# A change to a kernel

A Trainium2 kernel in Tile for eight cores. Each change is traced through the code before it is run; then its result is given, and at the end why.

## The inputs

From the reference program:

~~~python
kernel_name = 'mk_sandwich_d1_jaxref_r4_da7661'
~~~

The reference program's inputs, by name, type and shape, before any split over the cores:

~~~text
L0_attn_x: bfloat16 [2, 4096, 256]
L0_attn_ln1_w: bfloat16 [256]
L0_attn_ln1_b: bfloat16 [256]
L0_attn_Wqk: bfloat16 [64, 256]
L0_attn_bqk: bfloat16 [64]
L0_attn_Wv: bfloat16 [512, 256]
L0_attn_bv: bfloat16 [512]
L0_attn_Wg: bfloat16 [512, 256]
L0_attn_bg: bfloat16 [512]
L0_attn_Wo: bfloat16 [256, 512]
L0_attn_bo: bfloat16 [256]
L0_attn_ln2_w: bfloat16 [256]
L0_attn_ln2_b: bfloat16 [256]
L0_attn_gamma: bfloat16 [4, 64]
L0_attn_beta: bfloat16 [4, 64]
L0_attn_pos_emb: bfloat16 [65]
L0_ffn_wg: bfloat16 [32, 256]
L0_ffn_w1: bfloat16 [32, 256, 256]
L0_ffn_w2: bfloat16 [32, 256, 256]
L0_ffn_w3: bfloat16 [32, 256, 256]
L0_ffn_sw1: bfloat16 [256, 256]
L0_ffn_sw2: bfloat16 [256, 256]
L0_ffn_sw3: bfloat16 [256, 256]
~~~

## The kernel

This version passes the check below.

~~~python
import numpy as np
import ml_dtypes
import concourse.bass as bass
import concourse.tile as tile
from concourse import mybir
from concourse.libnrt import PhysicalAddress, get_dma_mask_from_physical, logical_to_physical_core_id
BF = mybir.dt.bfloat16
F16 = mybir.dt.float16
I32 = mybir.dt.int32
U32 = mybir.dt.uint32
F32 = mybir.dt.float32
ACT = mybir.ActivationFunctionType
OP = mybir.AluOpType
AX = mybir.AxisListType
EPS = 1e-5
ALL = [list(range(8))]
CAP = 1280.0
PARTS = [(0, 2), (2, 8)]
BS = [64, 128]
NOV = [15, 23]
UNC = [5, 12]
NST = [32 * b // 128 for b in BS]
NSB = [NST[p] + NOV[p] for p in range(2)]
def input_shard_spec():
    return {"L0_attn_x": ("core_a", ("core_b", "hbm"), None)}
def _consts():
    bf = ml_dtypes.bfloat16
    half = 32
    pos = np.arange(4096, dtype=np.float32)
    inv = (np.float32(10000.0) ** (-np.arange(half, dtype=np.float32) / np.float32(half))).astype(np.float32)
    ang = (pos[None, :] * inv[:, None]).astype(np.float32)
    s, c = np.sin(ang), np.cos(ang)
    cs = np.concatenate([c, c, -s, s], 0)
    i64 = np.eye(64, dtype=np.float32)
    j2 = np.block([[i64, i64], [i64, i64]])
    tri = (np.arange(128)[:, None] < np.arange(128)[None, :]).astype(np.float32)
    oh = np.zeros((65, 128), np.float32)
    for k in range(127):
        oh[min(abs(k - 63), 32), k] = 1.0
    fl = np.zeros((64, 128), np.float32)
    for j in range(128):
        fl[63 - (j % 64), j] = 1.0
    mask = np.full((128, 128), -1e30, np.float32)
    mask[:64, :64] = 0
    mask[64:, 64:] = 0
    fl2 = np.zeros((128, 128), np.float32)
    fl2[:64] = fl
    oh2 = np.zeros((128, 128), np.float32)
    oh2[:65] = oh
    cb = np.concatenate([np.eye(128, dtype=np.float32), j2, tri, fl2, oh2], 1)
    er = np.arange(32, dtype=np.float32)
    sb = [np.tile(np.concatenate([er * b + 1, 32 * b - b - er * b])[None], (128, 1)) for b in BS]
    cf = np.concatenate([np.arange(128, dtype=np.float32)[:, None], mask] + sb, 1)
    nt = PARTS[1][1] - PARTS[1][0]
    rid = ((np.arange(nt)[None, :, None] * 128 + np.arange(128)[:, None, None]) * 4 + np.arange(4)[None, None, :]).astype(np.int32)
    zr = np.zeros((128, 258), np.float16)
    zr[:, 256:258] = np.full((128, 1), 1 << 24, np.int32).view(np.float16)
    return dict(
        cs=cs.astype(bf), cb=cb.astype(bf), cf=cf, rid=rid.reshape(128, nt * 4), zr=zr.view(np.int32),
        lt=(np.arange(8)[None, :] < np.arange(8)[:, None]).astype(np.float32),
    )
def kernel(tc, ins, outs):
    nc = tc.nc
    out = outs[0]
    I = {k.replace("L0_", ""): v for k, v in ins.items()}
    V, S, G, T, Y = nc.vector, nc.scalar, nc.gpsimd, nc.tensor, nc.sync
    con = {k: nc.inline_tensor(v, name="c_" + k) for k, v in _consts().items()}
    from contextlib import ExitStack
    with ExitStack() as es:
        es.enter_context(nc.allow_low_precision(reason="16-bit kernel"))
        es.enter_context(nc.allow_non_contiguous_dma(reason="small vectors"))
        cp = es.enter_context(tc.sbuf_pool(name="cp", bufs=1))
        wk = es.enter_context(tc.sbuf_pool(name="wk", bufs=2))
        ps = es.enter_context(tc.psum_pool(name="ps", bufs=2))
        pm = es.enter_context(tc.psum_pool(name="pm", bufs=5))
        turn = [0, 0]
        def PA():
            turn[0] += 1
            return ps.tile([128, 512], F32, name="pa") if turn[0] % 3 == 0 else pm.tile([128, 512], F32, name="b")
        def PT(dt):
            turn[1] += 1
            if turn[1] % 2:
                return ps.tile([128, 4, 128], dt, name="pt", bufs=1)
            return pm.tile([128, 8, 128], dt, name="b")[:, 0:4]
        aps = es.enter_context(ExitStack())
        ap = aps.enter_context(tc.sbuf_pool(name="ap", bufs=1))
        wns = es.enter_context(ExitStack())
        wnp = wns.enter_context(tc.sbuf_pool(name="wnp", bufs=1))
        def ct(name, shape, dt=BF):
            return cp.tile(shape, dt, name=name)
        def at_(name, shape, dt=BF):
            return ap.tile(shape, dt, name=name)
        def wn_(name, shape, dt=BF):
            return wnp.tile(shape, dt, name=name)
        order = tc.manual_schedule(engines={mybir.EngineType.SP})
        order.__enter__()
        xs = ct("xs", [128, 8, 256])
        xv = I["attn_x"].rearrange("b (t p) d -> p (b t) d", p=128)
        Y.dma_start(out=xs[:, 0:4], in_=xv[:, 0:4])
        S.dma_start(out=xs[:, 4:8], in_=xv[:, 4:8])
        cb = ct("cb", [128, 640])
        Y.dma_start(out=cb[:], in_=con["cb"][:, :])
        ident, j2, tri = cb[:, 0:128], cb[:, 128:256], cb[:, 256:384]
        fl, oh = cb[0:64, 384:512], cb[0:65, 512:640]
        ra = wn_("ra", [8, 128])
        rb = wn_("rb", [9, 128])
        wqk = wn_("wqk", [64, 256])
        G.dma_start(out=wqk[:], in_=I["attn_Wqk"][:, :])
        Y.dma_start(out=ra[0:2], in_=I["attn_ln1_w"].rearrange("(c p) -> c p", p=128))
        Y.dma_start(out=ra[2:4], in_=I["attn_ln1_b"].rearrange("(c p) -> c p", p=128))
        Y.dma_start(out=ra[4:8], in_=I["attn_bg"].rearrange("(c p) -> c p", p=128))
        G.dma_start(out=rb[0:1, 0:64], in_=I["attn_bqk"].rearrange("(o d) -> o d", o=1))
        G.dma_start(out=rb[1:5, 0:64], in_=I["attn_gamma"][:, :])
        G.dma_start(out=rb[5:9, 0:64], in_=I["attn_beta"][:, :])
        wvn = wn_("wvn", [128, 4, 256])
        Y.dma_start(out=wvn[:], in_=I["attn_Wv"].rearrange("(c p) d -> p c d", p=128))
        pid_y = Y.partition_id()
        cs = at_("cs", [128, 1024])
        Y.dma_start(out=cs[:], in_=con["cs"][:, bass.ds((pid_y % 4) * 1024, 1024)])
        wgn = wn_("wgn", [128, 4, 256])
        G.dma_start(out=wgn[:], in_=I["attn_Wg"].rearrange("(c p) d -> p c d", p=128))
        rows = ct("rows", [1, 768])
        G.dma_start(out=rows[:, 0:512], in_=I["attn_bv"].rearrange("(o d) -> o d", o=1))
        pe = wn_("pe", [65, 1])
        Y.dma_start(out=pe[:], in_=I["attn_pos_emb"].rearrange("(p o) -> p o", o=1))
        cf = ct("cf", [128, 257], F32)
        Y.dma_start(out=cf[:], in_=con["cf"][:, :])
        iota, maskt = cf[:, 0:1], cf[:, 1:129]
        base1 = [cf[:, 129:161], cf[:, 193:225]]
        dbase = [cf[:, 161:193], cf[:, 225:257]]
        won = wn_("won", [128, 2, 512])
        G.dma_start(out=won[:], in_=I["attn_Wo"].rearrange("(c p) d -> p c d", p=128))
        wrn = wn_("wrn", [32, 256])
        Y.dma_start(out=wrn[:], in_=I["ffn_wg"][:, :])
        Y.dma_start(out=rows[:, 512:768], in_=I["attn_bo"].rearrange("(o d) -> o d", o=1))
        w2b = ct("w2b", [128, 2, 256])
        G.dma_start(out=w2b[:, 0], in_=I["attn_ln2_w"].rearrange("(o d) -> o d", o=1).broadcast_to([128, 256]))
        G.dma_start(out=w2b[:, 1], in_=I["attn_ln2_b"].rearrange("(o d) -> o d", o=1).broadcast_to([128, 256]))
        ltm = ct("ltm", [128, 8], F32)
        Y.dma_start(out=ltm[:], in_=con["lt"][bass.ds(pid_y, 1), :].broadcast_to([128, 8]))
        nt1 = PARTS[1][1] - PARTS[1][0]
        rid = ct("rid", [128, nt1 * 4], I32)
        Y.dma_start(out=rid[:], in_=con["rid"][:, :])
        zr = ct("zr", [128, 129], I32)
        G.dma_start(out=zr[:], in_=con["zr"][:, :])
        sw13 = ct("sw13", [128, 2, 512])
        sw2 = ct("sw2", [128, 2, 256])
        Y.dma_start(out=sw13[:, :, 0:256], in_=I["ffn_sw1"].rearrange("(c p) h -> p c h", p=128))
        Y.dma_start(out=sw13[:, :, 256:512], in_=I["ffn_sw3"].rearrange("(c p) h -> p c h", p=128))
        Y.dma_start(out=sw2[:], in_=I["ffn_sw2"].rearrange("(c p) h -> p c h", p=128))
        WD = [256, 258]
        xed = [nc.dram_tensor("xe%d" % p, [NSB[p] * 128, WD[p]], F16) for p in range(2)]
        flg = ct("flg", [128, 2], F32)
        flgi = ct("flgi", [1, 2], I32)
        y0d = nc.dram_tensor("y0d", [NSB[0] * 128, 256], BF)
        y1d = nc.dram_tensor("y1d", [nt1 * 512, 256], BF)
        zrh = zr[:].bitcast(F16)
        w13 = ct("w13", [128, 32, 2, 512])
        w2a = ct("w2a", [128, 32, 2, 256])
        def zero(p):
            for r0 in range(0, NSB[p], 4):
                m = min(4, NSB[p] - r0)
                Y.dma_start(out=xed[p][r0 * 128:(r0 + m) * 128, :].rearrange("(a b) d -> a b d", a=128), in_=zrh[:, 0:WD[p]].unsqueeze(1).broadcast_to([128, m, WD[p]]))
        def wload(e0, e1):
            for e in range(e0, e1):
                for nm, dst in (("w1", w13[:, e, :, 0:256]), ("w3", w13[:, e, :, 256:512]), ("w2", w2a[:, e])):
                    Y.dma_start(out=dst, in_=I["ffn_" + nm].rearrange("e (c p) h -> p e c h", p=128)[:, e])
        ones1 = ct("ones1", [1, 128])
        V.memset(ones1[:], 1.0)
        ones = ct("ones", [128, 128])
        V.memset(ones[:], 1.0)
        MAGIC = 8388608.0
        neg32 = ct("neg32", [128, 32], F32)
        V.memset(neg32[:], -MAGIC)
        nbx = ct("nbx", [128, 4, 33], F32)
        V.memset(nbx[:], MAGIC)
        epc = ct("epc", [128, 2], F32)
        V.memset(epc[:, 0:1], EPS)
        V.memset(epc[:, 1:2], EPS * EPS)
        id16 = ct("id16", [128, 128], F16)
        V.tensor_copy(id16[:], ident)
        def rsqrt(dst, src, n, eps_col=0, scale=1.0):
            t = wk.tile([128, 8], F32, name="rs", bufs=4)
            S.activation(t[:, 0:n], src, ACT.Sqrt, bias=epc[:, eps_col:eps_col + 1], scale=scale)
            V.reciprocal(dst, t[:, 0:n])
        def apart(key, inst):
            tc.declare_no_dep(inst.ins, group=key, reason="rows of one scatter group are distinct") if key in grouped else None
            grouped.add(key)
            tc.add_to_no_dep_group(key, inst.ins)
        grouped = set()
        dum = ct("dum", [128, 1], F32)
        def sqrt_table(after):
            S.activation(dum[:], after, ACT.Sqrt, scale=0.0, bias=epc[:, 0:1])
        def stats(src, dst):
            st = wk.tile([128, 6], F32, name="st", bufs=4)
            V.bn_stats(out=st[:], in_=src)
            V.bn_aggr(out=dst, in_=st[:])
        sqrt_table(epc[:, 0:1])
        wz = ct("wz", [128, 512])
        G.memset(wz[:], 0.0)
        for _ in range(3):
            pw = PA()
            for _ in range(4):
                T.matmul(pw[:], lhsT=wz[:, 0:128], rhs=wz[:], start=True, stop=True)
        V.tensor_copy(rb[:, 64:96], rb[:, 32:64])
        V.tensor_copy(rb[:, 96:128], rb[:, 0:32])
        svf = ct("svf", [128, 24], F32)
        pt = PT(BF)
        T.transpose(pt[:, 0, 0:8], ra[:], ident[0:8, 0:8])
        T.transpose(pt[:, 1, 0:9], rb[:], ident[0:9, 0:9])
        V.tensor_copy(svf[:, 0:8], pt[:, 0, 0:8])
        V.tensor_copy(svf[:, 8:17], pt[:, 1, 0:9])
        xn = ct("xn", [128, 8, 256], F16)
        hT = at_("hT", [128, 2, 1024], F16)
        mv = ct("mv", [128, 8, 2], F32)
        r1 = ct("r1", [128, 8], F32)
        for h in range(2):
            for t in range(h * 4, h * 4 + 4):
                stats(xs[:, t], mv[:, t])
            rsqrt(r1[:, h * 4:h * 4 + 4], mv[:, h * 4:h * 4 + 4, 1], 4, 1, 1.0 + EPS)
            for t in range(h * 4, h * 4 + 4):
                V.tensor_scalar(out=xn[:, t], in0=xs[:, t], scalar1=mv[:, t, 0:1], scalar2=r1[:, t:t + 1], op0=OP.subtract, op1=OP.mult)
            for c in range(2):
                pt = PT(F16)
                for j in range(4):
                    T.transpose(pt[:, j], xn[:, h * 4 + j, c * 128:(c + 1) * 128], id16[:])
                V.tensor_scalar(out=hT[:, c, h * 512:(h + 1) * 512], in0=pt.rearrange("p a b -> p (a b)"), scalar1=svf[:, c:c + 1], scalar2=svf[:, 2 + c:3 + c], op0=OP.mult, op1=OP.add)
        S.activation(dum[:], r1[:, 7:8], ACT.Silu, scale=0.0)
        def transpose_to(dst_fn, src_fn, n, npart=128):
            for b0 in range(0, n, 4):
                m = min(4, n - b0)
                pt = PT(BF)
                for j in range(m):
                    T.transpose(pt[:, j, 0:npart], src_fn(b0 + j), ident[0:npart, 0:npart])
                dst_fn(b0, m, pt)
        wqkT = at_("wqkT", [128, 2, 128])
        def qk_evac(b, m, pt):
            V.tensor_copy(wqkT[:, :, 0:64], pt[:, 0:2, 0:64])
            V.tensor_copy(wqkT[:, :, 64:96], pt[:, 0:2, 32:64])
            V.tensor_copy(wqkT[:, :, 96:128], pt[:, 0:2, 0:32])
        transpose_to(qk_evac, lambda j: wqk[:, j * 128:(j + 1) * 128], 2, npart=64)
        wvT = at_("wvT", [128, 2, 512])
        wgT = at_("wgT", [128, 2, 512])
        for nat, dst in ((wvn, wvT), (wgn, wgT)):
            transpose_to(lambda b, m, pt, dst=dst: S.copy(dst[:, b // 4].rearrange("p (c q) -> p c q", c=4), pt),
                         lambda j, nat=nat: nat[:, j % 4, (j // 4) * 128:(j // 4 + 1) * 128], 8)
        woT = at_("woT", [128, 4, 256])
        transpose_to(lambda b, m, pt: S.copy(woT[:, b // 2:b // 2 + 2].rearrange("p e (c q) -> p e c q", c=2), pt.rearrange("p (e c) q -> p e c q", c=2)),
                     lambda j: won[:, j % 2, (j // 2) * 128:(j // 2 + 1) * 128], 8)
        wrT = ct("wrT", [128, 2, 32])
        transpose_to(lambda b, m, pt: V.tensor_copy(wrT[:], pt[:, 0:2, 0:32]), lambda j: wrn[:, j * 128:(j + 1) * 128], 2, npart=32)
        dsc = nc.dram_tensor("posrow", [1, 128], BF)
        pr = PA()
        T.matmul(pr[0:1, 0:128], lhsT=pe[:], rhs=oh, start=True, stop=True)
        prow = at_("prow", [1, 128])
        V.tensor_copy(prow[:], pr[0:1, 0:128])
        G.dma_start(out=dsc[:, :], in_=prow[:])
        hank = at_("hank", [64, 128])
        for h in range(2):
            G.dma_start(out=hank[:, h * 64:(h + 1) * 64], in_=bass.AP(tensor=dsc, offset=0, ap=[[1, 64], [1, 64]]))
        zero(0)
        wload(0, 8)
        zero(1)
        wload(8, 32)
        wns.close()
        ap2 = aps.enter_context(tc.sbuf_pool(name="ap2", bufs=1))
        def ap2_(name, shape, dt=BF):
            return ap2.tile(shape, dt, name=name)
        qk2 = at_("qk2", [128, 1024], F16)
        for h in range(2):
            pq = PA()
            for c in range(2):
                T.matmul(pq[:], lhsT=wqkT[:, c], rhs=hT[:, c, h * 512:(h + 1) * 512], start=c == 0, stop=c == 1)
            S.activation(qk2[:, h * 512:(h + 1) * 512], pq[:], ACT.Silu, bias=svf[:, 8:9])
        hd = {}
        for i in (3, 2, 0, 1):
            t = at_("hd%d" % i, [128, 1024], F16)
            tmp = t
            V.tensor_scalar(out=tmp[:], in0=qk2[:], scalar1=svf[:, 9 + i:10 + i], scalar2=svf[:, 13 + i:14 + i], op0=OP.mult, op1=OP.add)
            V.tensor_tensor(out=t[:], in0=tmp[:], in1=cs[:], op=OP.mult)
            hd[i] = t
        vt = ap2_("vt", [128, 8, 512], F16)
        for t in range(8):
            pv = PA()
            for c in range(2):
                T.matmul(pv[:], lhsT=hT[:, c, t * 128:(t + 1) * 128], rhs=wvT[:, c], start=c == 0, stop=False)
            T.matmul(pv[:], lhsT=ones1[:], rhs=rows[:, 0:512], start=False, stop=True)
            S.activation(vt[:, t], pv[:], ACT.Silu)
        lk = at_("lk", [128, 8, 64], F16)
        pl = PA()
        for t in range(8):
            T.matmul(pl[:, t * 64:(t + 1) * 64], lhsT=hd[3][:, t * 128:(t + 1) * 128], rhs=j2[:, 0:64], start=True, stop=True)
        V.tensor_copy(lk[:].rearrange("p a b -> p (a b)"), pl[:])
        pk = PA()
        for t in range(8):
            T.matmul(pk[0:64], lhsT=lk[:, t], rhs=vt[:, t], start=t == 0, stop=t == 7)
        kvm = at_("kvm", [64, 512], F16)
        V.tensor_scalar(out=kvm[:], in0=pk[0:64], scalar1=1.0 / 4096, scalar2=None, op0=OP.mult)
        kva = ap2_("kva", [64, 8, 512], F16)
        with tc.collective(replica_groups=ALL, shared_outs=[kva[:]], sems=1) as cc:
            inc = cc.remote_dma_broadcast_einops(kva[:], kvm[:], remote_sem=cc.sems[0], repeat="R p f -> S p R f")
            cc.wait_inc(cc.sems[0], inc, acquire=[kva[:]])
        pb = PA()
        T.matmul(pb[:, 0:128], lhsT=fl, rhs=hank[:], start=True, stop=True)
        biasT = at_("biasT", [128, 128], F32)
        V.tensor_tensor(out=biasT[:], in0=pb[:, 0:128], in1=maskt, op=OP.add)
        kk2 = at_("kk2", [128, 1024], F16)
        at = at_("at", [128, 8, 128])
        for h in range(2):
            pkk = PA()
            T.matmul(pkk[:], lhsT=j2, rhs=hd[2][:, h * 512:(h + 1) * 512], start=True, stop=True)
            V.tensor_copy(kk2[:, h * 512:(h + 1) * 512], pkk[:])
        for h in range(2):
            psc = PA()
            for j in range(4):
                t = h * 4 + j
                T.matmul(psc[:, j * 128:(j + 1) * 128], lhsT=kk2[:, t * 128:(t + 1) * 128], rhs=hd[0][:, t * 128:(t + 1) * 128], start=True, stop=True)
            sc = at_("sc%d" % h, [128, 4, 128], F32)
            V.scalar_tensor_tensor(out=sc[:], in0=psc[:].rearrange("p (a b) -> p a b", a=4), scalar=1.0 / 64, in1=biasT[:].unsqueeze(1).broadcast_to([128, 4, 128]), op0=OP.mult, op1=OP.add)
            V.scalar_tensor_tensor(out=at[:, h * 4:h * 4 + 4], in0=sc[:], scalar=0.0, in1=sc[:], op0=OP.max, op1=OP.mult)
        gT = ap2_("gT", [128, 4, 1024], F16)
        for ec in range(4):
            for h in range(2):
                pg = PA()
                for c in range(2):
                    T.matmul(pg[:], lhsT=wgT[:, c, ec * 128:(ec + 1) * 128], rhs=hT[:, c, h * 512:(h + 1) * 512], start=c == 0, stop=c == 1)
                S.activation(gT[:, ec, h * 512:(h + 1) * 512], pg[:], ACT.Silu, bias=svf[:, 4 + ec:5 + ec])
        pks = PA()
        b4 = (T.partition_id() // 4) * 4
        for r in range(4):
            T.matmul(pks[:], lhsT=j2[0:64, :], rhs=kva[:, bass.ds(b4 + r, 1), :].rearrange("p a b -> p (a b)"), start=r == 0, stop=r == 3)
        kvs = at_("kvs", [128, 512], F16)
        V.tensor_copy(kvs[:], pks[:])
        pdT = gT[:].bitcast(BF)
        mvs = ct("mvs", [128, 3, 8, 2], F32)
        rr = ct("rr", [128, 3, 8], F32)
        nm = ct("nm", [128, 3, 8], F32)
        lg = ct("lg", [128, 8, 32], F32)
        ml = ct("ml", [128, 8, 32], F32)
        mk = ct("mk", [128, 8, 32])
        posS = ct("posS", [128, 8, 32], F32)
        sl = ct("sl", [128, 8, 32], F32)
        s8 = ct("s8", [128, 8, 8], F32)
        t8 = ct("t8", [128, 8, 8], F32)
        ix = ct("ix", [128, 8, 4], U32)
        cntp = ct("cntp", [128, 2, 32], F32)
        er = []
        MAGIC = 8388608.0
        def negmr(dst, m, r):
            V.scalar_tensor_tensor(out=dst, in0=m, scalar=-1.0, in1=r, op0=OP.mult, op1=OP.mult)
        x1 = xs[:].bitcast(F16)
        xfT = xn[:].rearrange("p t d -> p (t d)").rearrange("p (c q) -> p c q", c=2)
        xfa = ct("xfa", [128, 2, 256], F16)
        xq1 = ct("xq1", [128, 2, 4, 258], F16)
        xqb = []
        xqs = lambda t: xq1[:, t - 2] if t < 4 else xqb[0][:, t - 4]
        xw = lambda t: xfa[:, t] if t < 2 else xqs(t)[:, 0, 0:256]
        G.tensor_copy(xq1[:, :, :, 256:258].bitcast(I32).rearrange("p t k o -> p (t k o)"), rid[:, 0:8])
        pas = {}
        def attend(h):
            for ec in range(4):
                po = PA() if h == 0 else pm.tile([128, 512], F32, name="b")
                T.matmul(po[:], lhsT=kvs[:, ec * 128:(ec + 1) * 128], rhs=hd[1][:, h * 512:(h + 1) * 512], start=True, stop=False)
                for j in range(4):
                    t = h * 4 + j
                    T.matmul(po[:, j * 128:(j + 1) * 128], lhsT=vt[:, t, ec * 128:(ec + 1) * 128], rhs=at[:, t], start=False, stop=j == 3)
                V.tensor_tensor(out=pdT[:, ec, h * 512:(h + 1) * 512], in0=po[:], in1=gT[:, ec, h * 512:(h + 1) * 512], op=OP.mult)
        def outproj(h):
            pr = ps.tile([128, 512], F32, name="pa") if h < 2 else pm.tile([128, 512], F32, name="b")
            pr = pr[:].rearrange("p (j d) -> p j d", j=2)
            for j in range(2):
                t = h * 2 + j
                for ec in range(4):
                    T.matmul(pr[:, j], lhsT=pdT[:, ec, t * 128:(t + 1) * 128], rhs=woT[:, ec], start=ec == 0, stop=False)
                T.matmul(pr[:, j], lhsT=ones1[:], rhs=rows[:, 512:768], start=False, stop=True)
            pas[h] = pr
        def ln2(h):
            pr = pas[h]
            tl = range(h * 2, h * 2 + 2)
            H = slice(h * 2, h * 2 + 2)
            for j, t in enumerate(tl):
                stats(pr[:, j], mvs[:, 0, t])
            rsqrt(rr[:, 0, H], mvs[:, 0, H, 1], 2)
            negmr(nm[:, 0, H], mvs[:, 0, H, 0], rr[:, 0, H])
            ob = wk.tile([128, 2, 256], F16, name="ob", bufs=4)
            for j, t in enumerate(tl):
                S.activation(ob[:, j], pr[:, j], ACT.Identity, bias=nm[:, 0, t:t + 1], scale=rr[:, 0, t:t + 1])
            return ob
        first = {}
        def order_after(a, b):
            tc.add_manual_dep(a.ins, b.ins.name, mybir.DependencyInfo(mybir.DependencyClass.NoSync, mybir.DependencyReason.DATA))
        def warm(n, name):
            for _ in range(n):
                pw = pm.tile([128, 512], F32, name="b")
                tr = T.matmul(pw[:], lhsT=wz[:, 0:128], rhs=wz[:], start=True, stop=True)
                tc.keep_in_program_order(tr)
        lasts = []
        st8 = {}
        for p in range(2):
            st8[p] = dict(off=base1[p], dcur=dbase[p], cap=None, capn=None, tot=None, ebs=[])
        def chain(h):
            p = 0 if h * 2 < PARTS[0][1] else 1
            ta, tb = h * 2, h * 2 + 2
            pa0, last = PARTS[p][0], tb == PARTS[p][1]
            n = 2
            ob = first[h]
            tl = range(ta, tb)
            H = P = slice(ta, tb)
            V.tensor_tensor(out=ob[:], in0=ob[:], in1=w2b[:, 0].unsqueeze(1).broadcast_to([128, 2, 256]), op=OP.mult)
            V.tensor_tensor(out=ob[:], in0=ob[:], in1=w2b[:, 1].unsqueeze(1).broadcast_to([128, 2, 256]), op=OP.add)
            for j, t in enumerate(tl):
                stats(ob[:, j], mvs[:, 1, t])
            rsqrt(rr[:, 1, H], mvs[:, 1, H, 1], 2)
            for j, t in enumerate(tl):
                V.scalar_tensor_tensor(out=x1[:, t], in0=ob[:, j], scalar=rr[:, 1, t:t + 1], in1=xs[:, t], op0=OP.mult, op1=OP.add)
            for j, t in enumerate(tl):
                stats(x1[:, t], mvs[:, 2, t])
            rsqrt(rr[:, 2, H], mvs[:, 2, H, 1], 2)
            negmr(nm[:, 1, H], mvs[:, 2, H, 0], rr[:, 2, H])
            for j, t in enumerate(tl):
                xwi = S.activation(xw(t), x1[:, t], ACT.Identity, bias=nm[:, 1, t:t + 1], scale=rr[:, 2, t:t + 1])
                if h == 3:
                    order_after(xwi, st_["xT"])
                if p == 1:
                    Y.dma_start(out=xqs(t)[:, 1:4, 0:256], in_=xqs(t)[:, 0:1, 0:256].broadcast_to([128, 3, 256]))
            negmr(nm[:, 2, H], mvs[:, 1, H, 0], rr[:, 1, H])
            pt = ps.tile([128, 4, 128], F16, name="pt", bufs=1)
            for c in range(2):
                for j, t in enumerate(tl):
                    tr = T.transpose(pt[:, c * 2 + j], xw(t)[:, c * 128:(c + 1) * 128], id16[:])
                    if h == 3 and c == 0 and j == 0:
                        order_after(tr, st_["mm"])
            S.copy(xfT[:, :, h * 256:(h + 1) * 256], pt[:].rearrange("p (c j) q -> p c (j q)", c=2))
            plg = ps.tile([128, n, 32], F32, name="pa")
            for t in tl:
                for c in range(2):
                    T.matmul(plg[:, t - ta], lhsT=xfT[:, c, t * 128:(t + 1) * 128], rhs=wrT[:, c], start=c == 0, stop=c == 1)
            if h == 2:
                warm(6, "a")
            gm = wk.tile([128, n, 8], F32, name="gm")
            S.copy(lg[:, P], plg[:])
            V.tensor_reduce(out=gm[:], in_=plg[:].rearrange("p t (g k) -> p t g k", k=4), axis=AX.X, op=OP.max)
            g8 = wk.tile([128, n, 8], F32, name="g8")
            for j in range(n):
                V.max(out=g8[:, j], in_=gm[:, j])
            for j in range(n):
                V.tensor_scalar(out=gm[:, j], in0=gm[:, j], scalar1=g8[:, j, 3:4], scalar2=-2e30, op0=OP.is_lt, op1=OP.mult)
            V.tensor_tensor(out=ml[:, P].rearrange("p t (g k) -> p (t g) k", k=4), in0=plg[:].rearrange("p t (g k) -> p (t g) k", k=4), in1=gm[:].rearrange("p t g -> p (t g)").unsqueeze(2).broadcast_to([128, n * 8, 4]), op=OP.add)
            for t in tl:
                V.max(out=t8[:, t], in_=ml[:, t])
            V.tensor_tensor(out=mk[:, P], in0=ml[:, P], in1=t8[:, P, 3:4].broadcast_to([128, n, 32]), op=OP.is_ge)
            pos = ps.tile([128, n + 1, 32], F32, name="pa")
            for u in range(pa0, tb):
                T.matmul(pos[:, n], lhsT=ones[:], rhs=mk[:, u], start=u == pa0, stop=u == tb - 1)
            for t in tl:
                for u in range(pa0, t):
                    T.matmul(pos[:, t - ta], lhsT=ones[:], rhs=mk[:, u], start=u == pa0, stop=False)
                T.matmul(pos[:, t - ta], lhsT=tri, rhs=mk[:, t], start=t == pa0, stop=True)
            if h == 2:
                warm(2, "b")
            a = st8[p]
            nb = wk.tile([128, 4, 32], F32, name="nb", bufs=3)
            if a["cap"] is None:
                V.tensor_scalar(out=nb[:, 0], in0=pos[:, n], scalar1=1.0 / 128, scalar2=0.5 - 0.5 / 128 - BS[p] / 128.0, op0=OP.mult, op1=OP.add)
            else:
                V.scalar_tensor_tensor(out=nb[:, 0], in0=pos[:, n], scalar=1.0 / 128, in1=a["capn"][:], op0=OP.mult, op1=OP.subtract)
            V.tensor_scalar(out=nbx[:, h, 1:33], in0=nb[:, 0], scalar1=MAGIC, scalar2=MAGIC, op0=OP.add, op1=OP.max)
            tot = 0.0 if a["tot"] is None else a["tot"]
            V.tensor_tensor_scan(out=nb[:, 3], data0=nbx[:, h, 0:32], data1=neg32[:], initial=tot, op0=OP.add, op1=OP.add)
            V.scalar_tensor_tensor(out=nb[:, 3], in0=nb[:, 3], scalar=128.0, in1=a["dcur"], op0=OP.mult, op1=OP.add)
            V.tensor_tensor(out=sl[:, P], in0=pos[:, 0:n], in1=a["off"].unsqueeze(1).broadcast_to([128, n, 32]), op=OP.add)
            dl = wk.tile([128, n, 32], F32, name="dl")
            nd = nb[:, 3].unsqueeze(1).broadcast_to([128, n, 32])
            if a["cap"] is None:
                V.scalar_tensor_tensor(out=dl[:], in0=pos[:, 0:n], scalar=float(BS[p]), in1=nd, op0=OP.is_ge, op1=OP.mult)
            else:
                V.tensor_tensor(out=dl[:], in0=pos[:, 0:n], in1=a["cap"][:].unsqueeze(1).broadcast_to([128, n, 32]), op=OP.is_ge)
                V.tensor_tensor(out=dl[:], in0=dl[:], in1=nd, op=OP.mult)
            V.tensor_tensor(out=sl[:, P], in0=sl[:, P], in1=dl[:], op=OP.add)
            V.tensor_tensor(out=sl[:, P], in0=sl[:, P], in1=mk[:, P], op=OP.mult)
            for t in tl:
                V.max(out=s8[:, t], in_=sl[:, t])
            V.tensor_scalar(out=ix[:, P], in0=s8[:, P, 0:4], scalar1=-1.0, scalar2=None, op0=OP.add)
            for k in range(4):
                for t in tl:
                    with tc.issue_after(lasts[0]) if lasts else ExitStack():
                        inst = G.indirect_dma_start(out=xed[p][:, :], out_offset=bass.IndirectOffsetOnAxis(ap=ix[:, t, k:k + 1], axis=0), in_=xw(t) if p == 0 else xqs(t)[:, k], in_offset=None)
                    lasts[:] = [inst.ins]
                    apart("xe%d" % p, inst)
            V.tensor_tensor_scan(out=nb[:, 2], data0=nbx[:, h, 1:33], data1=neg32[:], initial=tot, op0=OP.add, op1=OP.add)
            S.copy(posS[:, P], pos[:, 0:n])
            eb = ct("eb%d" % h, [128, 1], F32)
            V.tensor_scalar(out=nb[:, 0], in0=nb[:, 2], scalar1=iota, scalar2=None, op0=OP.is_le, op1=OP.add, accum_out=eb[:])
            a["ebs"].append(eb)
            if not last:
                q = ct("st%d" % h, [128, 6, 32], F32)
                V.tensor_scalar(out=nb[:, 1], in0=nbx[:, h, 1:33], scalar1=-MAGIC, scalar2=None, op0=OP.add)
                V.scalar_tensor_tensor(out=q[:, 0], in0=nb[:, 1], scalar=0.0, in1=nb[:, 3], op0=OP.is_gt, op1=OP.mult)
                V.tensor_tensor(out=q[:, 1], in0=q[:, 0], in1=a["off"], op=OP.add)
                if a["cap"] is None:
                    V.tensor_scalar(out=q[:, 2], in0=nb[:, 1], scalar1=128.0, scalar2=float(BS[p]), op0=OP.mult, op1=OP.add)
                else:
                    V.scalar_tensor_tensor(out=q[:, 2], in0=nb[:, 1], scalar=128.0, in1=a["cap"][:], op0=OP.mult, op1=OP.add)
                V.tensor_scalar(out=q[:, 3], in0=q[:, 2], scalar1=1.0 / 128, scalar2=-0.5 + 0.5 / 128, op0=OP.mult, op1=OP.add)
                V.tensor_tensor(out=q[:, 4], in0=q[:, 1], in1=q[:, 2], op=OP.add)
                V.tensor_scalar(out=q[:, 4], in0=q[:, 4], scalar1=-1.0, scalar2=32.0 * BS[p] + 1, op0=OP.mult, op1=OP.add)
                V.tensor_copy(q[:, 5, 0:1], nb[:, 2, 31:32])
                a.update(off=q[:, 1], cap=q[:, 2], capn=q[:, 3], dcur=q[:, 4], tot=q[:, 5, 0:1])
            else:
                S.copy(cntp[:, p], pos[:, n])
                for e2 in a["ebs"][:-1]:
                    V.tensor_tensor(out=eb[:], in0=eb[:], in1=e2[:], op=OP.add)
                over = ct("over%d" % p, [128, 4], F32)
                for i in range(1, len(a["ebs"])):
                    V.tensor_scalar(out=over[:, i:i + 1], in0=eb[:], scalar1=32.0 * i, scalar2=-32.0, op0=OP.is_ge, op1=OP.mult)
                for i in range(1, len(a["ebs"])):
                    V.tensor_tensor(out=eb[:], in0=eb[:], in1=over[:, i:i + 1], op=OP.add)
                V.tensor_scalar(out=eb[:], in0=eb[:], scalar1=31.0, scalar2=None, op0=OP.min)
                dg = wk.tile([128, 128], BF, name="dg")
                V.tensor_scalar(out=dg[:], in0=ident, scalar1=eb[:], scalar2=None, op0=OP.mult)
                pe_ = ps.tile([128, 512], F32, name="pa")
                T.matmul(pe_[:, 0:128], lhsT=ones[:], rhs=dg[:], start=True, stop=True)
                e_i = ct("e_i%d" % p, [1, 128], I32)
                V.tensor_copy(e_i[:], pe_[0:1, 0:128])
                er.append(e_i)
                V.tensor_scalar(out=flg[:, p:p + 1], in0=nb[:, 2, 31:32], scalar1=float(-UNC[p]), scalar2=0.0, op0=OP.add, op1=OP.max)
        sqrt_table(gT[:, 3, 1023:1024])
        attend(0)
        outproj(0)
        outproj(1)
        first[0] = ln2(0)
        first[1] = ln2(1)
        chain(0)
        attend(1)
        outproj(2)
        outproj(3)
        aps.close()
        mo = es.enter_context(tc.sbuf_pool(name="mo", bufs=1))
        fo = mo.tile([128, 8, 256], BF, name="fo")
        mv5 = mo.tile([128, 8, 2], F32, name="mv5")
        r5 = mo.tile([128, 3, 8], F32, name="r5")
        shT = mo.tile([128, 8, 2, 128], BF, name="shT")
        xbs = es.enter_context(ExitStack())
        xqp = xbs.enter_context(tc.sbuf_pool(name="xqp", bufs=1))
        xbp = xbs.enter_context(tc.sbuf_pool(name="xbp", bufs=4))
        xqb.append(xqp.tile([128, 4, 4, 258], F16, name="xq"))
        G.tensor_copy(xqb[0][:, :, :, 256:258].bitcast(I32).rearrange("p t k o -> p (t k o)"), rid[:, 8:24])
        first[2] = ln2(2)
        first[3] = ln2(3)
        chain(1)
        pin = tc.keep_in_program_order
        pcs, fus, ygs = {}, {}, {}
        dwv = xqb[0][:].rearrange("p t k o -> p (t k o)")[:, 0:4096].rearrange("p (t k q) -> p t k q", t=8, k=4)
        dws = lambda t: dwv[:, t]
        yga = xq1[:].bitcast(BF).rearrange("p t k o -> p (t k o)")[:, 0:2048].rearrange("p (t k q) -> p t k q", t=2, k=4)
        wfl = w13[:].rearrange("p e c h -> p (e c h)")
        ev = wfl[:, 0:14336].rearrange("p (t r d) -> p t r d", t=8, r=7)
        ygb = wfl[:, 16384:16384 + 8192].rearrange("p (t k d) -> p t k d", t=8, k=4)
        for t in range(8):
            ygs[t] = yga[:, t] if t < PARTS[0][1] else ygb[:, t]
        y0r = y0d.rearrange("(s q) d -> q s d", q=128)
        def diag(t, dw):
            for k in range(4):
                V.tensor_scalar(out=dw[:, k], in0=ident, scalar1=cl["w4"][:, t, k:k + 1], scalar2=None, op0=OP.mult)
            return dw
        def fetch(t):
            for k in range(4):
                G.indirect_dma_start(out=ygs[t][:, k], out_offset=None, in_=y0d[:, :], in_offset=bass.IndirectOffsetOnAxis(ap=ix[:, t, k:k + 1], axis=0))
        def combine_sum(t):
            pcs[t] = pm.tile([128, 512], F32, name="b")[:, 0:256]
            for hc in range(2):
                T.matmul(pcs[t][:], lhsT=shT[:, t, hc], rhs=sw2[:, hc], start=hc == 0, stop=False)
            for k in range(4):
                T.matmul(pcs[t][:], lhsT=dws(t)[:, k], rhs=ygs[t][:, k], start=False, stop=k == 3)
        def combine_stats(t):
            st = wk.tile([128, 6], F32, name="st", bufs=4)
            pin(V.bn_stats(out=st[:], in_=pcs[t][:]))
            pin(V.bn_aggr(out=mv5[:, t], in_=st[:]))
            pin(S.activation(r5[:, 2, t:t + 1], mv5[:, t, 1:2], ACT.Sqrt, bias=epc[:, 0:1]))
        def combine_norm(t):
            pin(V.reciprocal(r5[:, 0, t:t + 1], r5[:, 2, t:t + 1]))
            pin(V.scalar_tensor_tensor(out=r5[:, 1, t:t + 1], in0=mv5[:, t, 0:1], scalar=-1.0, in1=r5[:, 0, t:t + 1], op0=OP.mult, op1=OP.mult))
            fus[t] = wk.tile([128, 256], F32, name="fu")
            pin(S.activation(fus[t][:], pcs[t][:], ACT.Identity, bias=r5[:, 1, t:t + 1], scale=r5[:, 0, t:t + 1]))
        def combine_out(t):
            pin(V.scalar_tensor_tensor(out=fo[:, t], in0=fus[t][:], scalar=nm[:, 2, t:t + 1], in1=x1[:, t], op0=OP.add, op1=OP.add))
        def gates():
            pp = ml
            wt = mo.tile([128, 8, 32], F32, name="wt")
            zz = ct("zz", [128, 8], F32)
            ws = ct("ws", [128, 8], F32)
            mx = ct("mx", [128, 8], F32)
            cnt = mo.tile([128, 32], F32, name="cnt")
            cna = mo.tile([128, 8, 32], F32, name="cna")
            bas = mo.tile([128, 2, 32], F32, name="bas")
            w4 = mo.tile([128, 8, 4], F32, name="w4")
            cl["w4"] = w4
            wide = lambda x: x.unsqueeze(2).broadcast_to([128, 8, 32])
            pin(V.tensor_tensor(out=cnt[:], in0=cntp[:, 0], in1=cntp[:, 1], op=OP.add))
            with tc.collective(replica_groups=ALL, shared_outs=[cna[:]], sems=1) as cc:
                inc = cc.remote_dma_broadcast_einops(cna[:], cnt[:], remote_sem=cc.sems[0], repeat="R p f -> S p R f")
                cc.wait_inc(cc.sems[0], inc, acquire=[cna[:]])
            V.tensor_reduce(out=mx[:], in_=lg[:], axis=AX.X, op=OP.max)
            V.tensor_tensor(out=lg[:], in0=lg[:], in1=wide(mx[:]), op=OP.subtract)
            yield
            S.activation(lg[:], lg[:], ACT.Tanh, scale=0.5)
            V.tensor_scalar(out=pp[:], in0=lg[:], scalar1=-1.0, scalar2=1.0, op0=OP.mult, op1=OP.add)
            yield
            yield
            for q in range(4):
                pin(V.reciprocal(pp[:, q * 2:q * 2 + 2], pp[:, q * 2:q * 2 + 2]))
                yield
            pin(V.scalar_tensor_tensor(out=pp[:], in0=lg[:], scalar=1.0, in1=pp[:], op0=OP.add, op1=OP.mult))
            V.tensor_tensor(out=wt[:], in0=pp[:], in1=mk[:], op=OP.mult)
            yield
            pin(V.tensor_reduce(out=zz[:], in_=pp[:], axis=AX.X, op=OP.add))
            yield
            pin(V.tensor_reduce(out=ws[:], in_=wt[:], axis=AX.X, op=OP.add))
            V.scalar_tensor_tensor(out=ws[:], in0=zz[:], scalar=1e-9, in1=ws[:], op0=OP.mult, op1=OP.add)
            V.reciprocal(ws[:], ws[:])
            V.tensor_tensor(out=wt[:], in0=wt[:], in1=wide(ws[:]), op=OP.mult)
            yield
            pin(V.tensor_tensor(out=cna[:], in0=cna[:], in1=wide(ltm[:]), op=OP.mult))
            yield
            pin(V.tensor_reduce(out=bas[:, 0], in_=cna[:].rearrange("p r e -> p e r"), axis=AX.X, op=OP.add))
            V.tensor_tensor(out=bas[:, 1], in0=bas[:, 0], in1=cntp[:, 0], op=OP.add)
            for p, (ta, tb) in enumerate(PARTS):
                V.tensor_tensor(out=posS[:, ta:tb], in0=posS[:, ta:tb], in1=bas[:, p:p + 1].broadcast_to([128, tb - ta, 32]), op=OP.add)
            yield
            yield
            pin(V.tensor_scalar(out=posS[:], in0=posS[:], scalar1=CAP, scalar2=None, op0=OP.is_lt))
            V.tensor_tensor(out=wt[:], in0=wt[:], in1=posS[:], op=OP.mult)
            yield
            eqs = []
            for q in range(5):
                if q < 4:
                    P = slice(q * 2, q * 2 + 2)
                    eq = wk.tile([128, 2, 4, 32], F32, name="eq")
                    pin(V.tensor_tensor(out=eq[:], in0=sl[:, P].unsqueeze(2).broadcast_to([128, 2, 4, 32]), in1=s8[:, P, 0:4].unsqueeze(3).broadcast_to([128, 2, 4, 32]), op=OP.is_equal))
                    pin(V.tensor_tensor(out=eq[:], in0=eq[:], in1=wt[:, P].unsqueeze(2).broadcast_to([128, 2, 4, 32]), op=OP.mult))
                    eqs.append(eq)
                if q:
                    pin(V.tensor_reduce(out=w4[:, q * 2 - 2:q * 2], in_=eqs[q - 1][:], axis=AX.X, op=OP.add))
                yield
        st_ = {}
        def load(p, s0, s1):
            m = s1 - s0
            xb = xbp.tile([128, 4, WD[p]], F16, name="xb%d" % p, bufs=6 if p == 0 else 5)
            Y.dma_start(out=xb[:, 0:m], in_=xed[p].rearrange("(s q) d -> q s d", q=128)[:, s0:s1])
            regs = [None] * m
            if s0 >= NST[p]:
                o = s0 - NST[p]
                _, regs = nc.values_load_multi_w_load_instructions(er[p][0:1, o:o + m], engines=[mybir.EngineType.PE], min_val=0, max_val=31, skip_runtime_bounds_check_because="clamped to 0..31")
            yb = xbp.tile([128, 4, 256], BF, name="yb", bufs=5)
            for j in range(m):
                st_[(p, s0 + j)] = dict(xb=xb, j=j, rv=regs[j], yb=yb, last=j == m - 1)
        def gate_mul(ph, dst):
            sg = wk.tile([128, 256], BF, name="sg", bufs=3)
            S.activation(sg[:], ph[:, 0:256], ACT.Silu)
            V.tensor_tensor(out=dst, in0=ph[:, 256:512], in1=sg[:], op=OP.mult)
        def stage_x(u):
            k, p, s, ld = u
            if k == "S":
                return
            d = st_[(p, s)]
            pt = pm.tile([128, 8, 128], F16, name="b")
            for c in range(2):
                T.transpose(pt[:, c], d["xb"][:, d["j"], c * 128:(c + 1) * 128], id16[:])
            d["xT"] = wk.tile([128, 2, 128], F16, name="xT", bufs=3)
            st_["xT"] = (V.tensor_copy if k == "O" else S.copy)(d["xT"][:], pt[:, 0:2])
        def stage_1(u):
            k, p, s, ld = u
            ph = pm.tile([128, 512], F32, name="b")
            if k == "O":
                d = st_[(p, s)]
                for c in range(2):
                    T.matmul(ph[:], lhsT=d["xT"][:, c], rhs=w13[:, bass.ds(d["rv"], 1), c].rearrange("p a b -> p (a b)"), start=c == 0, stop=c == 1)
            else:
                if k == "S":
                    jobs = [(lambda c, q: sw13[:, c, q * 128:(q + 1) * 128], lambda c: xfT[:, c, s * 128:(s + 1) * 128], slice(0, 128))]
                else:
                    d = st_[(p, s)]
                    w = 64 if k == "P" else 128
                    ex = [2 * s, 2 * s + 1] if k == "P" else [s]
                    jobs = [(lambda c, q, e=e: w13[:, e, c, q * 128:(q + 1) * 128], lambda c, i=i: d["xT"][:, c, i * w:(i + 1) * w], slice(i * w, (i + 1) * w)) for i, e in enumerate(ex)]
                phv = ph[:].rearrange("p (q s) -> p q s", q=4)
                for wf, xf_, sl_ in jobs:
                    for q in range(4):
                        for c in range(2):
                            st_["mm"] = T.matmul(phv[:, q, sl_], lhsT=wf(c, q), rhs=xf_(c), start=c == 0, stop=c == 1)
            if k == "S":
                gate_mul(ph, shT[:, s].rearrange("p a b -> p (a b)"))
            else:
                d["hh"] = wk.tile([128, 256], BF, name="hh", bufs=3)
                gate_mul(ph, d["hh"][:])
                d["hT"] = d["hh"]
        def stage_2(u):
            k, p, s, ld = u
            if k != "O":
                return
            d = st_[(p, s)]
            pth = pm.tile([128, 8, 128], BF, name="b")
            for hc in range(2):
                T.transpose(pth[:, hc], d["hh"][:, hc * 128:(hc + 1) * 128], ident)
            hT_ = wk.tile([128, 256], BF, name="hT_", bufs=3)
            V.tensor_copy(hT_[:], pth[:, 0:2].rearrange("p a b -> p (a b)"))
            d["hT"] = hT_
        def stage_3(u):
            k, p, s, ld = u
            if k == "S":
                return
            d = st_[(p, s)]
            j = d["j"]
            py = ps.tile([128, 512], F32, name="pa") if p else pm.tile([128, 512], F32, name="b")
            ex = [2 * s, 2 * s + 1] if k == "P" else [s]
            for i, e in enumerate(ex):
                for hc in range(2):
                    w2_ = w2a[:, bass.ds(d["rv"], 1), hc].rearrange("p a b -> p (a b)") if k == "O" else w2a[:, e, hc]
                    T.matmul(py[:, i * 256:(i + 1) * 256], lhsT=d["hT"][:, hc * 128:(hc + 1) * 128], rhs=w2_, start=hc == 0, stop=hc == 1)
            if k == "P":
                S.copy(d["yb"][0:64, j], py[0:64, 0:256])
                V.tensor_copy(d["yb"][64:128, j], py[64:128, 256:512])
            else:
                S.copy(d["yb"][:, j], py[:, 0:256])
            if p == 1:
                apart("y1", G.indirect_dma_start(out=y1d[:, :], out_offset=bass.IndirectOffsetOnAxis(ap=d["xb"][:, j, 256:258].bitcast(U32), axis=0), in_=d["yb"][:, j], in_offset=None, bounds_check=nt1 * 512 - 1, oob_is_err=False))
            elif d["last"]:
                Y.dma_start(out=y0r[:, s - j:s + 1], in_=d["yb"][:, 0:j + 1])
        def run(units, hook=None, lead=None):
            n = len(units)
            st_["mm"] = None
            if lead is None:
                lead = range(n)
            for i in range(n + 3):
                for u, i0 in zip(units, lead):
                    if i0 == i and u[3]:
                        load(u[1], u[2], u[3])
                if i < n:
                    stage_x(units[i])
                if 1 <= i < n + 1:
                    stage_1(units[i - 1])
                if 2 <= i < n + 2:
                    (stage_2 if units[i - 2][0] == "O" else stage_3)(units[i - 2])
                if 3 <= i < n + 3 and units[i - 3][0] == "O":
                    stage_3(units[i - 3])
                if hook:
                    hook(i)
        def blocks(p, kind, lo, hi):
            return [(kind, p, s, min(s + 4, hi) if (s - lo) % 4 == 0 else 0) for s in range(lo, hi)]
        sh = [("S", 0, t, 0) for t in range(8)]
        ub = blocks(1, "E", 0, NST[1])
        ua = blocks(0, "O", NST[0], NST[0] + UNC[0])
        units = blocks(0, "P", 0, NST[0]) + ua + ub
        na = units.index(ub[1])
        rest = blocks(1, "O", NST[1], NST[1] + UNC[1])
        at0 = units.index(ub[11])
        rest = units[at0:] + rest
        units = units[:at0]
        for i, u in enumerate(rest):
            units.append(u)
            if i % 3 == 2 and sh:
                units.append(sh.pop(0))
        cl = {}
        gen = gates()
        GE = 43
        def hook(i):
            if i == 2:
                chain(3)
            if i >= 18:
                next(gen, None)
            if i == na + 3:
                for t in range(*PARTS[0]):
                    fetch(t)
            for t in range(8):
                if i - GE - 2 * t in (0, 1):
                    for k in range((i - GE) % 2 * 2, (i - GE) % 2 * 2 + 2):
                        pin(V.tensor_scalar(out=dws(t)[:, k], in0=ident, scalar1=cl["w4"][:, t, k:k + 1], scalar2=None, op0=OP.mult))
            if i == na + 4:
                V.tensor_tensor(out=flg[:, 0:1], in0=flg[:, 0:1], in1=flg[:, 1:2], op=OP.add)
                V.tensor_copy(flgi[:, 0:1], flg[0:1, 0:1])
        for u in units:
            if u[3] and not u[1]:
                load(0, u[2], u[3])
        chain(2)
        Y.dma_start(out=y0d[(NST[0] + UNC[0]) * 128:NSB[0] * 128, :].rearrange("(a b) d -> a b d", a=128), in_=zrh[:, 0:256].bitcast(BF).unsqueeze(1).broadcast_to([128, NOV[0] - UNC[0], 256]))
        run(units, hook, [max(i - 6, 14) if u[1] else -1 for i, u in enumerate(units)])
        order.__exit__(None, None, None)
        def combine_all(ts):
            n = len(ts)
            for i in range(n + 2):
                if i < n:
                    combine_sum(ts[i])
                    combine_stats(ts[i])
                if 0 < i <= n:
                    combine_norm(ts[i - 1])
                if i > 1:
                    combine_out(ts[i - 2])
        for _ in gen:
            pass
        combine_all(range(*PARTS[0]))
        fv = nc.values_load(flgi[0:1, 0:1], min_val=0, max_val=64, skip_runtime_bounds_check_because="a count of blocks")
        with tc.If(fv > 0):
            run(blocks(0, "O", NST[0] + UNC[0], NSB[0]) + blocks(1, "O", NST[1] + UNC[1], NSB[1]))
            for t in range(*PARTS[0]):
                fetch(t)
            combine_all(range(*PARTS[0]))
        ta, tb = PARTS[1]
        ov = out.rearrange("b (r t p) d -> p (b r) t d", p=128, t=8)
        for t in range(ta, tb):
            Y.dma_start(out=ygs[t], in_=y1d[(t - ta) * 512:(t - ta + 1) * 512, :].rearrange("(q k) d -> q k d", k=4))
        combine_all(range(ta, tb))
        with tc.collective(replica_groups=ALL, shared_outs=[ev], sems=8) as cc:
            for arm in tc.SwitchCoreId([mybir.EngineType.Pool, mybir.EngineType.SP]):
                home = arm.logical - arm.logical % 8
                phys = [logical_to_physical_core_id(home + r, arm.node_id_4) for r in range(8)]
                r = arm.logical % 8
                dst = PhysicalAddress.from_phys(phys[0], node_id=arm.node_id_4)
                if r == 0:
                    cc.wait_entry_barrier(synchronizes=[ev])
                    total = sum(bin(get_dma_mask_from_physical(phys[q], phys[0])).count("1") for q in range(1, 8))
                    for own, t in [(1, 0), (1, 1), (0, 0), (0, 1), (1, 2), (1, 3), (1, 4), (0, 2), (1, 5), (0, 3), (1, 6), (0, 4), (1, 7), (0, 5), (0, 6), (0, 7)]:
                        if own:
                            Y.dma_start(out=ov[:, 0, t], in_=fo[:, t])
                        else:
                            cc.wait_inc(cc.sems[t], total, acquire=[ev[:, t]])
                            Y.dma_start(out=ov[:, 1:8, t], in_=ev[:, t])
                else:
                    for t in range(8):
                        cc.remote_dma(ev[:, t, r - 1], fo[:, t], remote_sem=cc.sems[t], pid=dst.pnc, routing_id=dst.rid,
                                      dma_engine_mask=get_dma_mask_from_physical(phys[r], phys[0]))
~~~

## The check

Each version is built for the chip and then run in the instruction-level simulator with its race detector on. The run must end, and the outputs must be finite and agree with the reference within bounds. A version can fail by a data race, a semaphore race, a deadlock, NaN or inf, wrong values, a read of memory that it has not written, or a refusal by the build. The simulator fills memory that was never written with NaN and refuses most reads of bytes that still belong to an earlier tile. Tile gives a tile its slot at its first write; tiles of one tag take their slots in the order in which the code first writes them, while other ready work may be reordered; a deadlock over slots is found when the kernel is built.

## Change 1, to the kernel above

~~~diff
--- before.py
+++ after.py
@@ -18,7 +18,7 @@
 PARTS = [(0, 2), (2, 8)]
 BS = [64, 128]
 NOV = [15, 23]
-UNC = [5, 12]
+UNC = [1, 5]
 NST = [32 * b // 128 for b in BS]
 NSB = [NST[p] + NOV[p] for p in range(2)]
 def input_shard_spec():
~~~

### Trace

1. One hunk: `UNC = [5, 12]` becomes `UNC = [1, 5]`. UNC feeds `ua`, `rest`, `flg`, the zero fill of `y0d`, and the two `blocks` calls inside `tc.If(fv > 0)`. Through these it touches unit indices, tags `xb0`, `xb1`, `yb`, the hook times, and DRAM rows of `y0d` and `y1d`. No shape of a named tile changes.

2. Unit list. NST = [16, 32], NSB = [31, 55]. Before `rest`, the list is 16 P + 1 O + ub[0..10] = 28 units. `rest` holds 21 E + 5 O = 26. S units enter where `i % 3 == 2`: i = 2, 5, ..., 23, which is 8 pops. Is some `shT[:, t]` left unwritten? Exactly eight are needed, so all are written. One fewer trip group would have lost t = 7.

3. Hook range. n = 28 + 26 + 8 = 62, and `range(n + 3)` ends at i = 64. The diagonals need `i - 43 - 2*t in (0, 1)`, whose last trip is t = 7, i = 58. All `dws(t)` are written. `gates` starts at i = 18. Its eq steps are calls 15 to 19, at i = 32 to 36, so `w4` is complete before i = 43.

4. Part 0 results. `na` = index of ub[1] = 18. The only O unit of part 0 sits at 16, and its stage_3 comes at i = 19. `blocks(0,"O",16,17)` gives a load with m = 1, so `last` is true and `Y.dma_start(out=y0r[:, 16:17]...)` is issued there. `fetch` is coded at i = 21, after that write, so Tile sees the read after the write. `flg` is summed at i = 22, long after `chain(3)` at i = 2.

5. Does `fetch` meet unwritten rows of `y0d`? The zero fill covers rows 17*128 to 31*128, and `broadcast_to([128, 14, 256])` matches the 14 blocks of the destination. P units write blocks 0..15 and the O unit writes 16. All 31 blocks are written.

6. Loads. Part 0 loads before `run`: four P groups and one O, so 5 of 6 `xb0` slots. Part 1: ub[0] at index 17 has lead max(11, 14) = 14, before its stage_x at 17 and after `chain(3)` at i = 2. ub[4] at 21 has lead 15, ub[8] at 25 lead 19, ub[12] at 29 lead 23. Late: ub[28] at 50, O32 at 56 lead 50, O36 at 61 lead 55. ub[0..3] finish stage_3 at i = 22, so about three groups live together against 5 `xb1` slots. `yb` is first written in stage_3, group by group, within 5. No slot cycle appears.

7. SP follows program order. Could the load at i = 14 wait for scatters that need a later SP transfer? `chain(3)` issues its own `xqs` copies at i = 2, ahead of it, and its scatters need nothing from later y0 stores. That closes.

8. Overflow beyond the unconditional part. `flg[p] = max(nb[2,31] - UNC[p], 0)` uses the new numbers, so any block above 1 or 5 makes `fv > 0`. The branch runs 31 - 17 = 14 and 55 - 37 = 18 blocks; with 6 unconditional ones this is 38, as before (17 + 21). The expert indices `er[p][0:1, o:o+m]` reach 22, inside 128. The bound `max_val=64` holds for a sum of at most 32.

9. The branch may now really be taken. Are its inputs intact? `w13` is later overlaid by `ygb` and `ev`, but the `ygs[t]` loads for part 1 are coded after the If, and `ev` after that. `dws(0)`, `dws(1)` in `xqb[0]` are not rewritten; `shT`, `nm`, `x1` stay. `xed` was zeroed over all NSB blocks. `fetch` and `combine_all` for t = 0, 1 are repeated, replacing `fo[:, 0:2]` made with zero tail rows.

10. Part 1 rows: y1 scatters in the branch share group "y1", with distinct row ids and 1<<24 on empty rows caught by `bounds_check`. The reads of `y1d` follow the If, so missing rows are filled first. A barrier between cores cannot be skipped: neither collective lies inside the If. The loads in the branch use default leads, with groups of at most four blocks, so few slots and registers are held.

11. `chain(3)` uses `st_["mm"]` and `st_["xT"]` at i = 2; both come from P units 0 to 2, unchanged.

12. Forecast: every count moves consistently. The riskiest new access is the part 1 read of `y1d` rows belonging to overflow blocks past 5; `tc.If(fv > 0)` with its matching `blocks(1, "O", NST[1] + UNC[1], NSB[1])` closes it. What remains is the chance that a taken branch exposes something not evident in these lines.

Verdict before the run: it passes the check (chance of passing: 85 in 100).

### Result

The version passed the check.

## Why change 1 passed

A near version read memory that it had not written, or went out of bounds:

~~~text
concourse.bass_interp.WorkerFailure: Worker process crashed during simulation: 1 (exit code 1), 2 (exit code 1), 3 (exit code 1), 4 (exit code 1), 5 (exit code 1), 6 (exit code 1), 7 (exit code 1), 8 (exit code 1)
Worker 1 raised RuntimeError: Attempt to read data for sbuf tensor shT_870 (id: 113) accessed memory that's potentially conflicting with
- wvT_280 (line 92, id: 53)
(The other workers' errors are in this exception's `raised`, and on stderr.)
~~~

From that version to this one:

~~~diff
--- before.py
+++ after.py
@@ -19,5 +19,5 @@
 BS = [64, 128]
 NOV = [15, 23]
-UNC = [1, 2]
+UNC = [1, 5]
 NST = [32 * b // 128 for b in BS]
 NSB = [NST[p] + NOV[p] for p in range(2)]
~~~

The fragile place is the shared-expert work hidden in the unit list. `if i % 3 == 2 and sh:` places one `("S", 0, t, 0)` unit after every third entry of `rest`, and nothing later runs what is still left in `sh`. `rest` is the 21 E units ub[11] to ub[31] plus UNC[1] O units. With 5 it has 26 entries, so i = 2, 5, ..., 23 gives eight S units, and `gate_mul(ph, shT[:, s]...)` writes all of `shT`, t = 0 to 7, before `combine_sum` reads it.

With UNC[1] = 2, `rest` has 23 entries. The hits stop at i = 20, seven S units run, and `shT[:, 7]` is never written. `combine_sum(7)` still reads it as `lhsT=shT[:, t, hc]`. `shT` lives in pool `mo`, opened after `aps.close()`, so its bytes can still belong to `wvT` from pool `ap`. That is the near version's message: a read of `shT` that conflicts with `wvT`. The message names the two tensors; that the slice is t = 7 follows from the count. The rule that such a read is refused comes from the checker. The overflow blocks dropped from the main run move to `tc.If(fv > 0)`, whose bounds use the same UNC, and the zero fill of `y0d` starts at `NST[0] + UNC[0]`.

On a chip. No chip run of this version is shown, and a pass in the simulator leaves that open.

The trace in hindsight. The forecast was right. Step 2 decided it: 26 entries, eight pops, every `shT` slice written, with the remark that fewer would lose t = 7. No step that the result turns on is false. Step 10 miscounts in saying "neither collective": the code has three, for `kva`, `cna` and `ev`. Its conclusion holds, since none of them lies inside the If. Recounted: n = 62 and the last hook at i = 64, `w4` done at i = 36 against first use at 43, `na` = 18, 14 filled blocks of `y0d`, and 14 and 18 blocks in the branch. Step 12 ranked the `y1d` overflow rows as the riskiest access, while the near run shows the S count to be the edge. The pass also bears out step 6: a deadlock over slots would have been found when the kernel was built. It does not show whether any core took the branch, so steps 8 to 10 rest on the code for that path.

To carry over. When a change shortens a list that also paces other work, as `i % 3 == 2` does here, count whether that work is still fully emitted: eight S units need at least 24 entries in `rest`, so UNC[1] of at least 3.
